# Update-gate low-weight products issued ahead of the low-state wait, with tensor-engine filler work redistributed across the recurrence steps

A Trainium2 kernel in raw Bass, reviewed for correctness before it was run.

## The reference

~~~python
import numpy as np
import jax
import jax.numpy as jnp
def _softmax(x, axis=-1):
    return jax.nn.softmax(x, axis=axis)
def _gelu(x):
    return jax.nn.gelu(x, approximate=True)
def _silu(x):
    return jax.nn.silu(x)
def _sigmoid(x):
    return jax.nn.sigmoid(x)
def _layernorm(x, axis=-1, eps=1e-05):
    m = jnp.mean(x, axis=axis, keepdims=True)
    v = jnp.var(x, axis=axis, keepdims=True)
    return (x - m) / jnp.sqrt(v + eps)
def _scatter_add(tgt, idx, src, axis=0):
    return tgt.at[idx].add(src)
def _segment_sum(src, seg, n):
    return jax.ops.segment_sum(src, seg, n)
kernel_name = 'mk_cond_resid_d4_seqx_r4_186389'
def setup_inputs(seed: int=0):
    np.random.seed(seed)
    _w = jnp.asarray
    def _rec_inputs():
        import jax
        import jax.numpy as jnp
        _rk = jax.random.key(seed)
        x = -0.0002928 + 1 * jax.random.normal(jax.random.fold_in(_rk, 1), (8, 512, 256), jnp.float32)
        _lenS = 512 - jax.random.randint(jax.random.fold_in(_rk, 7), (8,), 0, max(1, 512 // 4) + 1, jnp.int32)
        _lenS2 = 512 - jax.random.randint(jax.random.fold_in(_rk, 8), (8,), 0, max(1, 512 // 4) + 1, jnp.int32)
        cond_1024 = 0.000887014 + 1.03683 * jax.random.normal(jax.random.fold_in(_rk, 11), (8, 256), jnp.float32)
        return (x, cond_1024)
    x, cond_1024 = _rec_inputs()
    def _L0_cond_setup():
        import jax, jax.numpy as jnp
        import numpy as np
        TOP_K = 2
        N_EXPERTS = 8
        N_SHARED = 1
        EPS = 1e-09
        key = jax.random.key(seed)
        ks = jax.random.split(key, 10)
        B, T, d = (2, 512, 256)
        h_s, h_r, E = (512, 128, N_EXPERTS)
        return {'x': jax.random.normal(ks[0], (B, T, d), jnp.float32), 't_emb': jax.random.normal(ks[1], (B, d), jnp.float32), 'router_w': jax.random.normal(ks[2], (E, d), jnp.float32) * 0.01, 'router_t_w': jax.random.normal(ks[3], (E, d), jnp.float32) * 0.01, 'router_bias': jnp.zeros((E,), jnp.float32), 'sw1': jax.random.normal(ks[4], (h_s, d), jnp.float32) * 0.02, 'sw3': jax.random.normal(ks[5], (h_s, d), jnp.float32) * 0.02, 'sw2': jax.random.normal(ks[6], (d, h_s), jnp.float32) * 0.02, 'rw1': jax.random.normal(ks[7], (E, h_r, d), jnp.float32) * 0.02, 'rw2': jax.random.normal(ks[8], (E, d, h_r), jnp.float32) * 0.02}
    _L0_cond_all = _L0_cond_setup()
    _L0_cond_in = {k: v for k, v in _L0_cond_all.items() if k in ('router_w', 'router_t_w', 'router_bias', 'sw1', 'sw3', 'sw2', 'rw1', 'rw2')}
    del _L0_cond_all
    def _L1_cond_setup():
        import jax, jax.numpy as jnp
        import numpy as np
        INV_SQRT2 = 0.7071067811865476
        key = jax.random.key(seed)
        k1, k2, k3, k4 = jax.random.split(key, 4)
        B, N, d = (8, 1024, 256)
        scale = 1.0 / np.sqrt(d)
        return {'v': jax.random.normal(k1, (B, N, d), dtype=jnp.float32), 'q_pool': jax.random.normal(k2, (B, d), dtype=jnp.float32), 'W1': jax.random.normal(k3, (d, d), dtype=jnp.float32) * scale, 'b1': jnp.zeros((d,), dtype=jnp.float32), 'W2': jax.random.normal(k4, (d, d), dtype=jnp.float32) * scale, 'b2': jnp.zeros((d,), dtype=jnp.float32)}
    _L1_cond_all = _L1_cond_setup()
    _L1_cond_in = {k: v for k, v in _L1_cond_all.items() if k in ('W1', 'b1', 'W2', 'b2')}
    del _L1_cond_all
    def _L2_cond_setup():
        import jax, jax.numpy as jnp
        import numpy as np
        RANK = 8
        LN_EPS = 1e-05
        key = jax.random.key(seed)
        ks = jax.random.split(key, 8)
        B, T, D = (16, 256, 256)
        A = 256
        I = 256
        OUT = D * RANK * 4
        s = 0.02
        return {'x': jax.random.normal(ks[0], (B, T, D), jnp.float32), 'ada_emb': jax.random.normal(ks[1], (B, A), jnp.float32), 'base_up': jax.random.normal(ks[2], (D, D), jnp.float32) * s, 'base_down': jax.random.normal(ks[3], (D, D), jnp.float32) * s, 'ln_gamma': jnp.ones((A,), jnp.float32), 'ln_beta': jnp.zeros((A,), jnp.float32), 'W1': jax.random.normal(ks[4], (A, I), jnp.float32) / np.sqrt(A), 'bias1': jnp.zeros((I,), jnp.float32), 'W2': jax.random.normal(ks[5], (I, OUT), jnp.float32) / np.sqrt(I), 'bias2': jnp.zeros((OUT,), jnp.float32)}
    _L2_cond_all = _L2_cond_setup()
    _L2_cond_in = {k: v for k, v in _L2_cond_all.items() if k in ('base_up', 'base_down', 'ln_gamma', 'ln_beta', 'W1', 'bias1', 'W2', 'bias2')}
    del _L2_cond_all
    def _L3_cond_setup():
        import jax, jax.numpy as jnp
        import numpy as np
        B, T, C = (64, 128, 256)
        key = jax.random.key(seed)
        ks = jax.random.split(key, 17)
        s_in = 1.0 / np.sqrt(C)
        def lin(kw, kb, fan_in):
            s = 1.0 / np.sqrt(fan_in)
            W = jax.random.uniform(kw, (C, fan_in), jnp.float32, -s, s)
            b = jax.random.uniform(kb, (C,), jnp.float32, -s, s)
            return (W, b)
        Wxz, bxz = lin(ks[0], ks[1], C)
        Whz, bhz = lin(ks[2], ks[3], C)
        Wxr, bxr = lin(ks[4], ks[5], C)
        Whr, bhr = lin(ks[6], ks[7], C)
        Wxh, bxh = lin(ks[8], ks[9], C)
        Whh, bhh = lin(ks[10], ks[11], C)
        Whq, bhq = lin(ks[12], ks[13], C)
        X = jax.random.normal(ks[14], (B, T, C), jnp.float32)
        h0 = jax.random.normal(ks[15], (B, C), jnp.float32)
        return {'X': X, 'h0': h0, 'Wxz': Wxz, 'bxz': bxz, 'Whz': Whz, 'bhz': bhz, 'Wxr': Wxr, 'bxr': bxr, 'Whr': Whr, 'bhr': bhr, 'Wxh': Wxh, 'bxh': bxh, 'Whh': Whh, 'bhh': bhh, 'Whq': Whq, 'bhq': bhq}
    _L3_cond_all = _L3_cond_setup()
    _L3_cond_in = {k: v for k, v in _L3_cond_all.items() if k in ('Wxz', 'bxz', 'Whz', 'bhz', 'Wxr', 'bxr', 'Whr', 'bhr', 'Wxh', 'bxh', 'Whh', 'bhh', 'Whq', 'bhq')}
    del _L3_cond_all
    return {'x': x, 'cond_1024': cond_1024, 'L0_cond_router_w': _L0_cond_in['router_w'], 'L0_cond_router_t_w': _L0_cond_in['router_t_w'], 'L0_cond_router_bias': _L0_cond_in['router_bias'], 'L0_cond_sw1': _L0_cond_in['sw1'], 'L0_cond_sw3': _L0_cond_in['sw3'], 'L0_cond_sw2': _L0_cond_in['sw2'], 'L0_cond_rw1': _L0_cond_in['rw1'], 'L0_cond_rw2': _L0_cond_in['rw2'], 'L1_cond_W1': _L1_cond_in['W1'], 'L1_cond_b1': _L1_cond_in['b1'], 'L1_cond_W2': _L1_cond_in['W2'], 'L1_cond_b2': _L1_cond_in['b2'], 'L2_cond_base_up': _L2_cond_in['base_up'], 'L2_cond_base_down': _L2_cond_in['base_down'], 'L2_cond_ln_gamma': _L2_cond_in['ln_gamma'], 'L2_cond_ln_beta': _L2_cond_in['ln_beta'], 'L2_cond_W1': _L2_cond_in['W1'], 'L2_cond_bias1': _L2_cond_in['bias1'], 'L2_cond_W2': _L2_cond_in['W2'], 'L2_cond_bias2': _L2_cond_in['bias2'], 'L3_cond_Wxz': _L3_cond_in['Wxz'], 'L3_cond_bxz': _L3_cond_in['bxz'], 'L3_cond_Whz': _L3_cond_in['Whz'], 'L3_cond_bhz': _L3_cond_in['bhz'], 'L3_cond_Wxr': _L3_cond_in['Wxr'], 'L3_cond_bxr': _L3_cond_in['bxr'], 'L3_cond_Whr': _L3_cond_in['Whr'], 'L3_cond_bhr': _L3_cond_in['bhr'], 'L3_cond_Wxh': _L3_cond_in['Wxh'], 'L3_cond_bxh': _L3_cond_in['bxh'], 'L3_cond_Whh': _L3_cond_in['Whh'], 'L3_cond_bhh': _L3_cond_in['bhh'], 'L3_cond_Whq': _L3_cond_in['Whq'], 'L3_cond_bhq': _L3_cond_in['bhq']}
def reference(x, cond_1024, L0_cond_router_w, L0_cond_router_t_w, L0_cond_router_bias, L0_cond_sw1, L0_cond_sw3, L0_cond_sw2, L0_cond_rw1, L0_cond_rw2, L1_cond_W1, L1_cond_b1, L1_cond_W2, L1_cond_b2, L2_cond_base_up, L2_cond_base_down, L2_cond_ln_gamma, L2_cond_ln_beta, L2_cond_W1, L2_cond_bias1, L2_cond_W2, L2_cond_bias2, L3_cond_Wxz, L3_cond_bxz, L3_cond_Whz, L3_cond_bhz, L3_cond_Wxr, L3_cond_bxr, L3_cond_Whr, L3_cond_bhr, L3_cond_Wxh, L3_cond_bxh, L3_cond_Whh, L3_cond_bhh, L3_cond_Whq, L3_cond_bhq):
    import jax
    import jax.numpy as jnp
    def _L0_cond_ref(x, t_emb, router_w, router_t_w, router_bias, sw1, sw3, sw2, rw1, rw2):
        import jax, jax.numpy as jnp
        import numpy as np
        TOP_K = 2
        N_EXPERTS = 8
        N_SHARED = 1
        EPS = 1e-09
        B, T, C = x.shape
        N = B * T
        x_flat = x.reshape(N, C)
        shared_out = jnp.einsum('nh,dh->nd', jax.nn.silu(x_flat @ sw1.T) * (x_flat @ sw3.T), sw2)
        t_bias = t_emb @ router_t_w.T
        t_bias_flat = jnp.broadcast_to(t_bias[:, None, :], (B, T, N_EXPERTS)).reshape(N, N_EXPERTS)
        s = jax.nn.sigmoid((x_flat @ router_w.T + t_bias_flat).astype(jnp.float32))
        sel_scores = s + router_bias
        _, topk_idx = jax.lax.top_k(sel_scores, TOP_K)
        s_sel = jnp.take_along_axis(s, topk_idx, axis=1)
        denom = jnp.sum(s_sel, axis=1, keepdims=True)
        gates = jnp.where(denom > EPS, s_sel / (denom + EPS), 1.0 / TOP_K).astype(x.dtype)
        combine = jnp.sum(gates[:, :, None] * jax.nn.one_hot(topk_idx, N_EXPERTS, dtype=x.dtype), axis=1)
        H = jax.nn.gelu(jnp.einsum('nd,ehd->enh', x_flat, rw1), approximate=False)
        O = jnp.einsum('enh,edh->end', H, rw2)
        routed_out = jnp.einsum('end,ne->nd', O, combine)
        out = (shared_out + routed_out) / (N_SHARED + TOP_K)
        return out.reshape(B, T, C)
    def _L1_cond_ref(v, q_pool, W1, b1, W2, b2):
        import jax, jax.numpy as jnp
        import numpy as np
        INV_SQRT2 = 0.7071067811865476
        B, N, d = v.shape
        h = jax.nn.silu(q_pool @ W1.T + b1)
        gate = jax.nn.sigmoid(h @ W2.T + b2)[:, None, :]
        levels = int(np.log2(N))
        a = v
        details = []
        for _ in range(levels):
            e, o = (a[:, 0::2], a[:, 1::2])
            details.append((e - o) * INV_SQRT2)
            a = (e + o) * INV_SQRT2
        a = a * gate
        for dc in reversed(details):
            dc = dc * gate
            e = (a + dc) * INV_SQRT2
            o = (a - dc) * INV_SQRT2
            n = e.shape[1]
            a = jnp.stack([e, o], axis=2).reshape(B, 2 * n, d)
        return v + a
    def _L2_cond_ref(x, ada_emb, base_up, base_down, ln_gamma, ln_beta, W1, bias1, W2, bias2):
        import jax, jax.numpy as jnp
        import numpy as np
        RANK = 8
        LN_EPS = 1e-05
        B, T, D = x.shape
        R = RANK
        mu = jnp.mean(ada_emb, axis=-1, keepdims=True)
        var = jnp.mean(jnp.square(ada_emb - mu), axis=-1, keepdims=True)
        c = (ada_emb - mu) / jnp.sqrt(var + LN_EPS) * ln_gamma + ln_beta
        h = jax.nn.gelu(c @ W1 + bias1, approximate=False)
        w = h @ W2 + bias2
        a1, b1, a2, b2 = [t.reshape(B, D, R) for t in jnp.split(w, 4, axis=-1)]
        u = jnp.einsum('btd,bdr->btr', x, a2)
        mid = jnp.einsum('btd,dl->btl', x, base_down) + jnp.einsum('btr,blr->btl', u, b2)
        mid = jax.nn.gelu(mid, approximate=False)
        v = jnp.einsum('blr,btl->btr', b1, mid)
        out = jnp.einsum('btl,kl->btk', mid, base_up) + jnp.einsum('bkr,btr->btk', a1, v)
        return x + out
    def _L3_cond_ref(X, h0, Wxz, bxz, Whz, bhz, Wxr, bxr, Whr, bhr, Wxh, bxh, Whh, bhh, Whq, bhq):
        import jax, jax.numpy as jnp
        import numpy as np
        B, T, C = (64, 128, 256)
        Xz = jnp.einsum('btc,hc->tbh', X, Wxz) + bxz
        Xr = jnp.einsum('btc,hc->tbh', X, Wxr) + bxr
        Xh = jnp.einsum('btc,hc->tbh', X, Wxh) + bxh
        def step(H, xs):
            xz, xr, xh = xs
            Z = jax.nn.sigmoid(xz + H @ Whz.T + bhz)
            R = jax.nn.sigmoid(xr + H @ Whr.T + bhr)
            H_tilda = jnp.tanh(xh + R * H @ Whh.T + bhh)
            H_new = Z * H + (1.0 - Z) * H_tilda
            Y = H_new @ Whq.T + bhq
            return (H_new, Y)
        _, Ys = jax.lax.scan(step, h0, (Xz, Xr, Xh))
        return jnp.transpose(Ys, (1, 0, 2))
    x = x + _L0_cond_ref(x, cond_1024, L0_cond_router_w, L0_cond_router_t_w, L0_cond_router_bias, L0_cond_sw1, L0_cond_sw3, L0_cond_sw2, L0_cond_rw1, L0_cond_rw2)
    x = x + _L1_cond_ref(x, cond_1024, L1_cond_W1, L1_cond_b1, L1_cond_W2, L1_cond_b2)
    x = x + _L2_cond_ref(x, cond_1024, L2_cond_base_up, L2_cond_base_down, L2_cond_ln_gamma, L2_cond_ln_beta, L2_cond_W1, L2_cond_bias1, L2_cond_W2, L2_cond_bias2)
    x = x + _L3_cond_ref(x, cond_1024, L3_cond_Wxz, L3_cond_bxz, L3_cond_Whz, L3_cond_bhz, L3_cond_Wxr, L3_cond_bxr, L3_cond_Whr, L3_cond_bhr, L3_cond_Wxh, L3_cond_bxh, L3_cond_Whh, L3_cond_bhh, L3_cond_Whq, L3_cond_bhq)
    return x
_drawn_inputs = setup_inputs
def setup_inputs(seed=0):
    import zlib
    import numpy as np
    out = dict(_drawn_inputs(seed))
    spreads = {'L0_cond_router_bias': (0.0, 0.768),
     'L1_cond_b1': (0.0, 0.8),
     'L1_cond_b2': (0.0, 0.8),
     'L2_cond_ln_gamma': (1.0, 0.2),
     'L2_cond_ln_beta': (0.0, 0.1),
     'L2_cond_bias1': (0.0, 0.1),
     'L2_cond_bias2': (0.0, 0.1)}
    factors = {'L0_cond_router_w': 8.0,
     'L0_cond_router_t_w': 8.0,
     'L0_cond_sw1': 7.049,
     'L0_cond_sw3': 6.947,
     'L0_cond_sw2': 6.848,
     'L0_cond_rw1': 6.133,
     'L0_cond_rw2': 6.005,
     'L2_cond_base_up': 3.933,
     'L2_cond_base_down': 3.835,
     'L3_cond_Wxz': 200.0,
     'L3_cond_bxz': 200.0,
     'L3_cond_Whz': 200.0,
     'L3_cond_bhz': 200.0,
     'L3_cond_Wxr': 200.0,
     'L3_cond_bxr': 64.0,
     'L3_cond_Whr': 64.0,
     'L3_cond_bhr': 64.0,
     'L3_cond_Wxh': 200.0,
     'L3_cond_bxh': 200.0,
     'L3_cond_Whh': 200.0,
     'L3_cond_bhh': 200.0,
     'L3_cond_Whq': 200.0,
     'L3_cond_bhq': 200.0}
    for name, (base, spread) in spreads.items():
        noise = np.random.default_rng([zlib.crc32(name.encode()), seed]).standard_normal(out[name].shape)
        drawn = base * np.exp(spread * noise) if base else spread * noise
        out[name] = jnp.asarray(drawn.astype(out[name].dtype))
    for name, factor in factors.items():
        out[name] = (out[name] * factor).astype(out[name].dtype)
    return out
~~~

## The kernel before

This version passed the check below.

Parts that the change does not touch are left out, as marked.

~~~python
from contextlib import ExitStack
import numpy as np
import concourse.bass as bass
from concourse import mybir
ALU = mybir.AluOpType
ACT = mybir.ActivationFunctionType
F32 = mybir.dt.float32
BF16 = mybir.dt.bfloat16
F16 = mybir.dt.float16
U32 = mybir.dt.uint32
AX_X = mybir.AxisListType.X
AX_XY = mybir.AxisListType.XY
P = 128
B, T, D = 8, 512, 256
KC = D // P
TOK = P
STEPS = TOK // B
BLOCKS = T // STEPS
HS = 512
EXPERTS, HR = 8, 128
RANK = 8
BR = B * RANK
ADAPT = 4 * RANK * D
HPARTS = 2
W_TOP, S_TOP = 14, 12
X_TOP, F_TOP = 14, 14
PARTS = ((0, 0), (0, 1), (1, 0))
SW1, SW3, RW1 = 0, HS, 2 * HS
X_RUN = 4 * KC * len(PARTS)
Y_RUN = KC * KC * len(PARTS)
TURN = 7
WARM = 7
WARM_CN, WARM_SHARED, WARM_GATED = 1, 4, 4
GATE_OPS = 13
QUADS = P // 32
EARLY = 12 * B
Z, R, H = range(3)
PAIRS = ((2, 1), (3, 0))
SPAN = 32
EPS_GATE, EPS_LN = 1e-9, 1e-5
LEAST_PEAK = 2.0 ** -40
EXPONENT_BITS = 0x7F800000
# ... lines 43 to 52 left out
def build(nc, a, out, gates_dram):
    with ExitStack() as ctx:
        def sb(name, shape, dt=F32):
            return ctx.enter_context(nc.sbuf_tensor(name, shape, dt))
        def ps(name, shape=(P, 512), dt=F32):
            return ctx.enter_context(nc.psum_tensor(name, list(shape), dt))
        def sem(name):
            return ctx.enter_context(nc.semaphore(name))
# ... lines 61 to 79 left out
        wrest = sb("wrest", [P, 3, KC, D])
        whp = sb("whp", [P, HPARTS, 3, KC, D], F16)
        wq = sb("wq", [P, KC, D])
        wqp = sb("wqp", [P, HPARTS, KC, D], F16)
# ... lines 84 to 185 left out
        def before(par, s):
            return (par, s - 1) if s else (1 - par, STEPS - 1)
        gate_rh = [ps(f"gate_rh{i}") for i in range(2)]
        gate_z = [ps(f"gate_z{i}") for i in range(2)]
        rh_ps = [t[:, :].rearrange("p (g k t) -> p g k t", g=2, k=KC) for t in gate_rh]
        z_ps = [t[:, :].rearrange("p (a k t) -> p a k t", a=HPARTS, k=KC) for t in gate_z]
        pair_ps = (gate_z[0][:, 0:D], gate_z[0][:, D:2 * D])
        spread_ps = (gate_z[1], gate_rh[1])
# ... lines 194 to 240 left out
        (scores_done, a1_done, a3_done, ex47_done, ex03_done, l0_done,
         u_done, mid_done, v_done, l2_done, y_done,
         score_exp, a1_sig, score_in, gating, sa_done, gs_done, pe47_done, ge47_done, pe03_done, ge03_done,
         x1_done, x2_done, um_done, g2_done, vm_done, x3_done, out_done) = (sem(n) for n in names)
        (r_done, z_done, h_done, rg_done, zg_done, ht_done, rh_hi, rh_all, rh_low, zsum_done, zh_done,
         st_hi, st_all, st_low) = (
            sem(n) for n in ("r_done", "z_done", "h_done", "rg_done", "zg_done", "ht_done", "rh_hi", "rh_all",
                             "rh_low", "zsum_done", "zh_done", "st_hi", "st_all", "st_low"))
        block = ctx.enter_context(nc.Block())
# ... lines 250 to 319 left out
        def _(pool):
            pool.dma_start(ident[:], a["ident"]).then_inc(ident_in, 16)
            pool.dma_start(l1b[:], a["l1b"]).then_inc(l1b_in, 16)
            pool.wait_ge(setup_dve, 3)
            pool.tensor_tensor(lnv[:, 2:3], lnv[:, 0:1], lnv[:, 1:2], ALU.pow).then_inc(setup_pool, 1)
            pool.memset(ah[:], 0.0).then_inc(zeroed, 1)
            def exp_scores(m):
                pool.wait_ge(score_in, count(m, 1))
                pool.tensor_tensor(expn[:], euler[:], score[:], ALU.pow).then_inc(score_exp, 1)
            def fit_sum(m):
                pool.wait_ge(xsum_done, fitted(m))
                pool.tensor_scalar(xsum16[:], xsum[:], LEAST_PEAK, None, ALU.max).then_inc(xsum16_done, 1)
            def fit_back(m, par):
                pool.wait_ge(xpow_done, fitted(m))
                pool.tensor_scalar(undo[:, par, 1:2], xpow[:], fback[:], None, ALU.mult).then_inc(undo_done, 1)
                pool.wait_ge(undo_done, fitted(m, 3) - 2)
                pool.tensor_scalar(undo[:, par, 0:1], undo[:, par, 1:2], 0.5, None, ALU.mult).then_inc(undo_done, 1)
                pool.tensor_tensor(undo[:, par, 2:3], undo[:, par, 1:2], undo[:, par, 1:2], ALU.mult).then_inc(undo_done, 1)
            pool.memset(euler[:], float(np.e)).then_inc(setup_pool, 1)
            pool.wait_ge(setup_pool, 2)
            exp_scores((0, 0))
            pool.wait_ge(gating, 1)
            exp_scores((0, 1))
            pool.wait_ge(gating, GATE_OPS + 1)
            exp_scores((0, 2))
            pool.wait_ge(w_scaled, 6)
            pool.tensor_tensor(whp[:, 1], wrest[:], whp[:, 0], ALU.subtract).then_inc(split_w, 1)
            fit_sum((0, 2))
            pool.wait_ge(scales_done, 2)
            fit_back((0, 2), 0)
            pool.wait_ge(qsum_done, 1)
            pool.tensor_scalar(qsum16[:], qsum[:], LEAST_PEAK, None, ALU.max).then_inc(qsum16_done, 1)
            def body(m, par, has_y, has_l23, has_l0, has_router):
                if has_router:
                    fit_sum(later(m, 3))
                    exp_scores(later(m, 3))
                    fit_back(later(m, 3), 1 - par)
            blocks(body)
        @block.tensor
        def _(pe):
            def mm(o, w, x, start, stop):
                return pe.matmul(o, w, x, start=start, stop=stop, skip_group_check=True)
            def mm_loaded(o, w, x, start, stop):
                return pe.add_instruction(mybir.InstMatmult(
                    start_tensor_calc=start, stop_tensor_calc=stop, tile_size=(P, P), tile_position=(0, 0),
                    bass_skip_group_check=True, ldweights=False, name=nc.get_next_instruction_name(),
                    engine=mybir.EngineType.PE, ins=[pe.lower_ap(x), pe.lower_ap(w, for_matmul_weights=True)],
                    outs=[pe.lower_ap(o)]))
            def scores(m, par, slot=0):
                pe.wait_ge(x_in[par], pair_count(m, 16))
                for k in range(KC):
                    i = mm(score_ps[slot], xt[:, par, k], rw[:, k], k == 0, k == KC - 1)
                return i
            def up_chunks(ps_, w, par, chunks, done, last):
                for c in chunks:
                    for k in range(KC):
                        i = mm(ps_[:, c % 4 * TOK:(c % 4 + 1) * TOK], w[:, k, c * P:(c + 1) * P], xt[:, par, k],
                               k == 0, k == KC - 1)
                if last:
                    i.then_inc(done, 1)
            def x_products(m2, par, lo, hi):
                for n in range(lo, hi):
                    run, at = divmod(n, X_RUN)
                    c, at = divmod(at, KC * len(PARTS))
                    k, part = divmod(at, len(PARTS))
                    wpart, xpart = PARTS[part]
                    p_, base, done = ((A1, SW1, a1_done), (A3, SW3, a3_done), (E47, RW1 + HS, ex47_done),
                                      (A1, RW1, ex03_done))[run]
                    if n == 0:
                        if m2[1] == 2:
                            pe.wait_ge(upw_done, 4)
                        pe.wait_ge(xlo_done, fitted(m2))
                    if n == 3 * X_RUN:
                        pe.wait_ge(sa_done, count(m2, 1))
                    i = mm(p_[:, c * TOK:(c + 1) * TOK], upw[:, wpart, k, base + c * P:base + (c + 1) * P],
                           x16[:, par, xpart, k], at == 0, at == KC * len(PARTS) - 1)
                    if n % X_RUN == X_RUN - 1:
                        i.then_inc(done, 1)
                return i
            def sum_x(m, slot=0):
                pe.wait_ge(xsum16_done, fitted(m))
                mm(xsum_ps[slot], ones16[:], xsum16[:], True, True).then_inc(xtot_done, 1)
            def sum_q():
                pe.wait_ge(qsum16_done, 1)
                mm(qsum_ps, ones16[:], qsum16[:], True, True).then_inc(qtot_done, 1)
            def l0_out(half, kind, chunks, start=False, done=None):
                for n, c in enumerate(chunks):
                    w = sw2 if kind == "s" else rw2
                    g = gs[:, c * TOK:(c + 1) * TOK] if kind == "s" else ge[:, c // 4, c % 4 * TOK:(c % 4 + 1) * TOK]
                    i = mm(l0_ps[:, half], w[:, c, half * P:(half + 1) * P], g, start and n == 0, False)
                if done is not None:
                    i.then_inc(done, 1)
            def mid_base(m, halves_=range(KC)):
                for half in halves_:
                    for k in range(KC):
                        if half == 0:
                            pe.wait_ge(x2_done, count(m, KC, k + 1 - KC))
                        mm(mid_ps[:, half], down[:, k, half * P:(half + 1) * P], x2[:, k],
                           half == 0 and k == 0, False)
            def low_in_rank(x, start=False):
                for k in range(KC):
                    i = mm(low_ps, a2b1[:, k], x[:, k], start and k == 0, k == KC - 1)
                return i
            def mid_low(m):
                pe.wait_ge(um_done, count(m, 1))
                for half in range(KC):
                    i = mm(mid_ps[:, half], low[:, 1, half * P:(half + 1) * P], um[:], False, True)
                i.then_inc(mid_done, 1)
            def up_base(m, halves_=range(KC), start=False):
                for half in halves_:
                    for k in range(KC):
                        i = mm(mid_ps[:, half], up[:, k, half * P:(half + 1) * P], g2[:, k],
                           start and half == 0 and k == 0, False)
                return i
            def up_low(m):
                pe.wait_ge(vm_done, count(m, 1))
                for half in range(KC):
                    i = mm(mid_ps[:, half], low[:, 1, half * P:(half + 1) * P], vm[:], False, True)
                i.then_inc(l2_done, 1)
            def project_part(par, lo, hi):
                for n in range(lo, hi):
                    at, k = divmod(n, KC)
                    g, half = (R, Z, H)[at // KC], at % KC
                    o = z_ps[par][:, 0, half] if g == Z else rh_ps[par][:, g - 1, half]
                    i = mm(o, wx[:, g, k, half * P:(half + 1) * P], x3[:, par, k], False, False)
                return i
            def y_products(m, par, lo, hi):
                if m[1] == 0 and lo == 0:
                    pe.wait_ge(wq_low, KC)
                for n in range(lo, hi):
                    half, at = divmod(n, KC * len(PARTS))
                    k, part = divmod(at, len(PARTS))
                    wpart, spart = PARTS[part]
                    i = mm(y_ps[:, half].rearrange("p (s b) -> p s b", b=B), wqp[:, wpart, k, half * P:(half + 1) * P],
                           state[:, par, :, k, :, 1 - spart], at == 0, at == KC * len(PARTS) - 1)
                if hi == Y_RUN:
                    i.then_inc(y_done, 1)
            def last_y(lo, hi):
                at = slice(lo * B, hi * B)
                for n, (wpart, spart) in enumerate(((0, 0), (1, 0), (0, 1))):
                    if spart == 1:
                        pe.wait_ge(st_low, STEPS * (BLOCKS - 1) + hi + 1)
                    for half in range(KC):
                        for k in range(KC):
                            i = mm(y_ps[:, half, at].rearrange("p (s b) -> p s b", b=B),
                                   wqp[:, wpart, k, half * P:(half + 1) * P], state[:, 1, lo:hi, k, :, 1 - spart],
                                   n == 0 and half == 0 and k == 0, n == 2 and k == KC - 1)
                i.then_inc(y_done, 1)
            def load_first(g, wpart):
                pe.ldweights(whp[:, wpart, g, 0, 0:P])
            def recur(p_, g, wpart, view, part, last=None, loaded=False):
                for half in range(KC):
                    for k in range(KC):
                        put = mm_loaded if loaded and half == 0 and k == 0 else mm
                        i = put(p_[:, half], whp[:, wpart, g, k, half * P:(half + 1) * P], view[:, k, part], False,
                               last is not None)
                if last is not None:
                    i.then_inc(last, 1)
            def update_gate(par, now, old):
                for wpart in range(HPARTS):
                    for half in range(KC):
                        for k in range(KC):
                            i = mm(z_ps[par][:, :, half, now].rearrange("p a c -> p c a"), whp[:, wpart, Z, k, half * P:(half + 1) * P],
                                   old[:, k], False, wpart == HPARTS - 1)
                return i
            def first_reset_gate():
                pr = rh_ps[0][:, 0, :, 0:B]
                parts = state[:, 1, STEPS - 1].rearrange("p k b a -> p k a b")
                pe.wait_ge(st_hi, 1)
                pe.wait_ge(st_low, 1)
                pe.wait_ge(split_w, 1)
                pe.wait_ge(seeded, 1)
                recur(pr, R, 0, parts, 1)
                recur(pr, R, 1, parts, 1)
                recur(pr, R, 0, parts, 0)
            def first_step():
                experts_03_chunk((0, 1), 1, 0)
                pe.wait_ge(x3_done, 1)
                pe.wait_ge(wx_scaled, 1)
                project_part(0, 0, 4).then_inc(r_done, 1)
                pe.wait_ge(wx_scaled, 2)
                pe.wait_ge(seeded, 2)
                project_part(0, 4, 8)
                update_gate(0, slice(0, B), state[:, 1, STEPS - 1]).then_inc(z_done, 1)
                pe.wait_ge(wx_scaled, 3)
                pe.wait_ge(rg_done, 1)
                project_part(0, 8, 12)
            def step(m, par, s):
                n = step_count(m, s)
                if n == 1:
                    first_step()
                    return
                now = slice(s * B, (s + 1) * B)
                pr = rh_ps[par][:, 0, :, now]
                bp, bs = before(par, s)
                old = state[:, bp, bs]
                parts = old.rearrange("p k b a -> p k a b")
                load_first(R, 0)
                pe.wait_ge(st_hi, n)
                recur(pr, R, 0, parts, 1, loaded=True)
                recur(pr, R, 1, parts, 1)
                load_first(R, 0)
                pe.wait_ge(st_low, n)
                recur(pr, R, 0, parts, 0, r_done, loaded=True)
                update_gate(par, now, old).then_inc(z_done, 1)
            def step_end(m, par, s):
                n = step_count(m, s)
                ph = rh_ps[par][:, 1, :, s * B:(s + 1) * B]
                load_first(H, 0)
                pe.wait_ge(rh_hi, n)
                recur(ph, H, 0, rhp, 0, loaded=True)
                recur(ph, H, 1, rhp, 0)
                load_first(H, 0)
                pe.wait_ge(rh_low, n)
                recur(ph, H, 0, rhp, 1, h_done, loaded=True)
            def set_bits(t):
                return mm(t[:, :], zeros[:, 0:P], zeros[:], True, True)
            def keep_busy(times):
                for n in range(times):
                    mm(A1[:, :], zeros[:, 0:P], zeros[:], True, True)
            def experts_03_chunk(m, par, c):
                if c == 0:
                    pe.wait_ge(sa_done, count(m, 1))
                    pe.wait_ge(xpow_done, 1)
                up_chunks(A1, rw1, par, range(c, c + 1), ex03_done, c == 3)
            def between_z_h(m, par, s, has_y, has_l23, has_l0, has_router):
                m1, m2 = later(m, 1), later(m, 2)
                q = 1 - par
                if has_y and s == 0:
                    y_products(later(m, -1), q, 0, 9)
                if has_l0:
                    if m[1] < 0 and s == 10:
                        experts_03_chunk(m2, par, 2)
                    if m[1] >= 0:
                        for at, lo, hi in ((1, 11, 20), (9, 52, 61), (10, 75, 84)):
                            if s == at:
                                x_products(m2, par, lo, hi)
                    if s == 11:
                        if has_router:
                            pe.wait_ge(xpow_done, fitted(later(m, 3)))
                        pe.wait_ge(gs_done, count(m2, 1))
                        l0_out(0, "s", (0, 1), start=True)
                    if s == 12:
                        l0_out(1, "s", (1, 2))
                    if s == 13:
                        l0_out(0, "r", (6, 7))
                    if s == 14:
                        l0_out(1, "r", (6, 7))
                        pe.wait_ge(ge03_done, count(m2, 1))
                    if s == 15:
                        l0_out(0, "r", (3,))
                        l0_out(1, "r", (0,))
                if has_l23:
                    if s == 2:
                        mid_base(m1, (1,))
                    if s == 3:
                        mid_low(m1)
                    if s == 4:
                        pe.wait_ge(g2_done, count(m1, 1))
                        low_in_rank(g2, start=True)
                    if s == 5:
                        pe.wait_ge(vm_done, count(m1, 1))
                        up_base(m1, (1,))
                    if s == 7:
                        project_part(q, 3, 5)
                    if s == 8:
                        project_part(q, 8, 10)
                if has_router and s == 6:
                    scores(later(m, 3), 1 - par).then_inc(scores_done, 1)
                if m[1] == BLOCKS - 2 and (s in (1, 6) or s > 8) or m[1] == BLOCKS - 1 and s > 0:
                    keep_busy(2)
            def between_steps(m, par, s, has_y, has_l23, has_l0, has_router):
                m1, m2 = later(m, 1), later(m, 2)
                q = 1 - par
                if has_y and s == 0:
                    y_products(later(m, -1), q, 9, Y_RUN)
                if has_l0:
                    if m[1] < 0 and s in (9, 10):
                        experts_03_chunk(m2, par, 2 * (s - 9) + 1)
                    if m[1] >= 0:
                        for at, lo, hi in ((0, 0, 11), (1, 20, 24), (2, 24, 28), (3, 28, 42), (4, 42, 46), (5, 46, 48),
                                           (8, 48, 52), (9, 61, 75), (10, 84, 96)):
                            if s == at:
                                x_products(m2, par, lo, hi)
                    if s == 11:
                        l0_out(0, "s", (2, 3))
                        l0_out(1, "s", (0,))
                    if s == 12:
                        l0_out(1, "s", (3,))
                        pe.wait_ge(ge47_done, count(m2, 1))
                        l0_out(0, "r", (4, 5))
                    if s == 13:
                        l0_out(1, "r", (4, 5))
                    if s == 14:
                        l0_out(0, "r", (0, 1, 2))
                    if s == 15:
                        l0_out(1, "r", (1, 2, 3), done=l0_done)
                        if m[1] < 0:
                            sum_q()
                if has_l23:
                    if s == 1:
                        mid_base(m1, (0,))
                    if s == 2:
                        low_in_rank(x2).then_inc(u_done, 1)
                    if s == 4:
                        up_base(m1, (0,)).then_inc(v_done, 1)
                    if s == 5:
                        up_low(m1)
                    if s == 6:
                        pe.wait_ge(x3_done, count(m1, 1))
                        pe.wait_ge(seeded, 2 * (m1[1] + 1))
                        project_part(q, 0, 3)
                    if s == 7:
                        if has_router:
                            sum_x(later(m, 3))
                        project_part(q, 5, 8)
                    if s == 8:
                        project_part(q, 10, 12)
                if m[1] == BLOCKS - 2 and (s > 8 or s in (3,)) or m[1] == BLOCKS - 1 and s > 0 and s != 5:
                    keep_busy(3)
                if m[1] == BLOCKS - 1 and s == 5:
                    pe.wait_ge(ysb_done, BLOCKS - 1)
                    last_y(0, EARLY // B)
                if m[1] == BLOCKS - 2 and s in (0, 5, 8):
                    keep_busy(1)
            def body(m, par, has_y, has_l23, has_l0, has_router):
                for s in range(STEPS):
                    step(m, par, s)
                    between_z_h(*filling(m, s))
                    step_end(m, par, s)
                    between_steps(*filling(m, s))
            def shared_up(m, par):
                pe.wait_ge(l0w_in, 16)
                up_chunks(A1, sw1, par, range(4), a1_done, True)
            def gated_up(m, par):
                pe.wait_ge(l0w3_in, 16)
                up_chunks(A3, sw3, par, range(4), a3_done, True)
            def experts_47(m, par):
                pe.wait_ge(l0r_in, 16)
                up_chunks(E47, rw1, par, range(4, 8), ex47_done, True)
            def experts_03(m, par):
                pe.wait_ge(sa_done, count(m, 1))
                up_chunks(A1, rw1, par, range(0, 4), ex03_done, True)
            def spread(m):
                pe.wait_ge(gating, count(m, GATE_OPS))
                for group in (1, 0):
                    for e in range(4):
                        i = mm(spread_ps[group][:, e * TOK:(e + 1) * TOK],
                               comb[:, 4 * group + e:4 * group + e + 1].to_broadcast([P, P]), ident[:], True, True)
                    i.then_inc(spread_done, 1)
            def out_shared(m):
                pe.wait_ge(gs_done, count(m, 1))
                pe.wait_ge(l0o_in, 32)
                l0_out(0, "s", (0, 1, 2, 3), start=True)
                l0_out(1, "s", (0, 1, 2, 3))
            def out_47(m):
                pe.wait_ge(ge47_done, count(m, 1))
                l0_out(0, "r", (4, 5, 6, 7))
                l0_out(1, "r", (4, 5, 6, 7))
            def out_03(m):
                pe.wait_ge(ge03_done, count(m, 1))
                l0_out(0, "r", (0, 1, 2, 3))
                l0_out(1, "r", (0, 1, 2, 3), done=l0_done)
            def adapt(p, part):
                slot = PAIRS[p][part]
                pe.wait_ge(ad2_in[slot], 16)
                for r in range(2):
                    shift = SPAN - B - (2 * part + r) * B
                    for k in range(KC):
                        for t in range(QUADS):
                            at = (slot * RANK + 2 * t + r) * D
                            i = mm(pair_ps[p][t * SPAN:(t + 1) * SPAN], ah[:, k, shift:shift + SPAN],
                                   aw2[:, k, at:at + D], part == 0 and r == 0 and k == 0, part == 1 and r == 1 and k == KC - 1)
                i.then_inc(adapt_pe, 1)
            m0, m1 = (0, 0), (0, 1)
            def warm(times):
                for n in range(times):
                    mm(gate_rh[0][:, :], zeros[:, 0:P], zeros[:], True, True)
            pe.wait_ge(blank, 1)
            warm(WARM)
            pe.wait_ge(cond_in, 32)
            pe.wait_ge(l0_in, 32)
            for k in range(KC):
                i = mm(A1[:, 0:EXPERTS], cond_tok[:, k], rtw[:, k], k == 0, k == KC - 1)
            i.then_inc(setup_pe, 1)
            scores(m0, 0).then_inc(scores_done, 1)
            warm(WARM_CN)
            pe.wait_ge(ident_in, 16)
            pe.wait_ge(ready_dve, 1)
            for k in range(KC):
                i = mm(E5[:, k * B:(k + 1) * B], cn[:, k * P:(k + 1) * P], ident[0:B, 0:B], True, True)
            i.then_inc(setup_pe, 1)
            warm(WARM_SHARED)
            pe.wait_ge(setup_dve, 4)
            shared_up(m0, 0)
            warm(WARM_GATED)
            gated_up(m0, 0)
            scores(m1, 1, 1).then_inc(scores_done, 1)
            pe.wait_ge(l1_in, 16)
            for half in range(KC):
                for k in range(KC):
                    i = mm(gate_rh[0][:, half * B:(half + 1) * B], l1w1[:, k, half * P:(half + 1) * P], condT[:, k],
                           k == 0, k == KC - 1)
            i.then_inc(setup_pe, 1)
            spread(m0)
            experts_47(m0, 0)
            experts_03(m0, 0)
            pe.wait_ge(ready_dve, 3)
            pe.wait_ge(l1w2_in, 16)
            for half in range(KC):
                for k in range(KC):
                    i = mm(gate_rh[0][:, half * B:(half + 1) * B], l1w2[:, k, half * P:(half + 1) * P], l1h[:, k],
                           k == 0, k == KC - 1)
            i.then_inc(setup_pe, 1)
            out_shared(m0)
            pe.wait_ge(ad_in, 16)
            pe.wait_ge(score_in, 2)
            for half in range(KC):
                for k in range(KC):
                    i = mm(gate_z[0][:, half * B:(half + 1) * B], aw1[:, k, half * P:(half + 1) * P], cT[:, k],
                           k == 0, k == KC - 1)
            i.then_inc(setup_pe, 1)
            out_47(m0)
            pe.wait_ge(ahead_in, 16)
            for k in range(KC):
                i = mm(score_ps[0], xahead[:, k], rw[:, k], k == 0, k == KC - 1)
            i.then_inc(scores_done, 1)
            out_03(m0)
            set_bits(gate_rh[1])
            set_bits(gate_z[1]).then_inc(bits_set, 1)
            pe.wait_ge(setup_dve, 8)
            pe.wait_ge(peaks_dve, 6)
            mm(gate_rh[0][0:5, 0:P], peak[:], ident[:], True, True).then_inc(peaks_pe, 1)
            shared_up(m1, 1)
            pe.wait_ge(peaks_dve, 8)
            mm(gate_rh[0][:, P:P + 5], ones4[:], peakd[:], True, True).then_inc(peaks_pe, 1)
            pe.wait_ge(zeroed, 1)
            pe.wait_ge(setup_act, 3)
            adapt(0, 0)
            adapt(0, 1)
            gated_up(m1, 1)
            pe.wait_ge(low_dve, 1)
            for k in range(KC):
                i = mm(gate_rh[0][:, k * P:(k + 1) * P], low[:, 0, k * P:(k + 1) * P], ident[:], True, True)
            i.then_inc(lowT_pe, 1)
            pe.wait_ge(l2_in, 16)
            mid_base(m0)
            pe.wait_ge(score_in, 3)
            up_chunks(E47, rw1, 1, range(4, 5), ex47_done, False)
            pe.wait_ge(ready_dve, 4)
            low_in_rank(x2).then_inc(u_done, 1)
            set_bits(gate_rh[0]).then_inc(bits_set, 1)
            up_chunks(E47, rw1, 1, range(5, 6), ex47_done, False)
            pe.wait_ge(sa_done, 2)
            sum_x((0, 2), 1)
            adapt(1, 0)
            up_chunks(E47, rw1, 1, range(6, 8), ex47_done, True)
            pe.wait_ge(low_dve, 2)
            mid_low(m0)
            pe.wait_ge(g2_done, 1)
            pe.wait_ge(gs_done, 2)
            for k in range(KC):
                i = mm(A3[:, 0:TOK], a2b1[:, k], g2[:, k], k == 0, k == KC - 1)
            i.then_inc(v_done, 1)
            adapt(1, 1)
            pe.wait_ge(up_in, 16)
            up_base(m0, start=True)
            pe.wait_ge(vm_done, 1)
            pe.wait_ge(low_dve, 3)
            up_low(m0)
            set_bits(gate_z[0]).then_inc(bits_set, 1)
            first_reset_gate()
            pe.wait_ge(x_in[0], 32)
# ... lines 793 to 797 left out
        def _(act):
# ... lines 799 to 808 left out
            def split_x(m, par):
                act.wait_ge(xfit_done, fitted(m))
                func(x16[:, par, 0], xt[:, par], ACT.Copy, scale=xfit[:]).then_inc(xhi_done, 1)
            def out_rows(m, hi=TOK):
                act.wait_ge(y_done, count(m, 1))
                for half in range(KC):
                    i = func(ysb[:, half, 0:hi], y_ps[:, half, 0:hi], ACT.Identity, scale=yscale[:],
                             bias=bq[:, half:half + 1])
                i.then_inc(ysb_done, 1)
# ... lines 818 to 875 left out
            def body(m, par, has_y, has_l23, has_l0, has_router):
                for s in range(STEPS):
                    n = step_count(m, s)
                    now = slice(s * B, (s + 1) * B)
                    act.wait_ge(r_done, n)
                    func(rg[:], rh_ps[par][:, 0, :, now], ACT.Tanh, scale=tanh_scale[R]).then_inc(rg_done, 1)
                    bp, bs = before(par, s)
                    act.wait_ge(st_all, n)
# ... lines 884 to 886 left out
                    act.wait_ge(h_done, n)
                    func(hin[:, :, :, 0], rh_ps[par][:, 1, :, now], ACT.Tanh, scale=tanh_scale[H]).then_inc(ht_done, 1)
                    after(*filling(m, s))
            act.dma_start(rtw[:], a["rtw"]).then_inc(l0_in, 16)
# ... lines 891 to 927 left out
            for g in range(3):
                func(whp[:, 0, g], wh[:, g], ACT.Copy, scale=wscale[:, g:g + 1]).then_inc(w_scaled, 1)
            act.wait_ge(scales_done, 2)
            func(upw[:, 0, :, SW1:SW1 + HS], sw1[:], ACT.Copy, scale=fscale[:]).then_inc(upw_hi, 1)
# ... lines 932 to 954 left out
        def _(dve):
# ... lines 956 to 959 left out
            def gate_op(m, k):
                if k == 0:
                    dve.wait_ge(score_exp, count(m, 1))
                    i = dve.tensor_scalar(exp1[:], expn[:], 1.0, None, ALU.add)
                else:
                    dve.wait_ge(gating, count(m, GATE_OPS, k - GATE_OPS))
                if k in (3, 4):
# ... lines 967 to 1082 left out
            def finish_l2(m, par):
                dve.wait_ge(l2_done, count(m, 1))
                dve.scalar_tensor_tensor(x3[:, par], x2[:], 2.0, mid_ps, ALU.mult, ALU.add).then_inc(x3_done, 1)
            def y_add(m, par, hi=TOK):
                dve.wait_ge(ysb_done, count(m, 1))
                if m[1] > 0:
                    dve.wait_ge(stored, count(m, 16, -16))
                dve.tensor_tensor(osb[:, :, 0:hi], ysb[:, :, 0:hi], x3[:, par, :, 0:hi], ALU.add).then_inc(out_done, 1)
            def early(m, par, s, has_y, has_l23, has_l0, has_router):
                m1, m2, m3 = later(m, 1), later(m, 2), later(m, 3)
# ... lines 1093 to 1146 left out
            def body(m, par, has_y, has_l23, has_l0, has_router):
                for s in range(STEPS):
                    n = step_count(m, s)
                    bp, bs = before(par, s)
                    old = hist[:, bp, bs, :, :, 1]
                    new = hist[:, par, s]
                    early(*filling(m, s))
                    dve.wait_ge(rg_done, n)
                    dve.scalar_tensor_tensor(rhp[:, :, 0], rg[:], 1.0, old, ALU.add, ALU.mult).then_inc(rh_hi, 1)
                    dve.scalar_tensor_tensor(rh[:], rg[:], 1.0, old, ALU.add, ALU.mult).then_inc(rh_all, 1)
                    z_now = z_ps[par][:, :, :, s * B:(s + 1) * B]
                    dve.wait_ge(z_done, n)
                    dve.tensor_reduce(zsum[:], z_now.rearrange("p a k c -> p k c a"), AX_X, ALU.add).then_inc(zsum_done, 1)
                    dve.wait_ge(rh_all, n)
# ... lines 1161 to 1317 left out
def kernel(**inputs):
# ... lines 1319 to 1330 left out
    arrays = {
# ... lines 1332 to 1352 left out
        "iota": np.tile(np.arange(EXPERTS, dtype=np.float32), (P, 1)),
        "own": np.stack([((rows_[:, None] % B == tok[None] % B) & (rows_[:, None] // (2 * B) % 2 == part)).astype(np.float32)
                         for part in range(2)], 1),
    }
    nc = _bacc.Bacc("TRN2", target_bir_lowering=False, num_devices=1)
    feeds, handles = {}, {}
    for name, v in arrays.items():
        v = np.ascontiguousarray(v)
        feeds[f"in_{name}"] = v
        handles[name] = nc.dram_tensor(f"in_{name}", v.shape, mybir.dt.from_np(v.dtype), kind="ExternalInput").ap()
    out = nc.dram_tensor("out_0", (P, KC, T * B), F32, kind="ExternalOutput").ap()
    gates_dram = nc.dram_tensor("gates_t", (P, 32), F32).ap()
# ... lines 1365 to 1369 left out
~~~

## The change

The change shortens the tensor-engine work that follows the `st_low` wait in each recurrence step. For half 0 of the update gate, the low-weight by high-state products are issued by `update_gate_first` as soon as `st_hi` arrives, and the negligible low-by-low term is dropped there. The filler work (`x_products`, `project_part`, `sum_x`) is spread again over the slots of steps 0 to 10, so that each slot better fits the time the tensor engine spends waiting. Two expert products and the `sum_x` matmul move into step 6, which relieves steps 7 and 8.

~~~diff
--- before.py
+++ after.py
@@ -474,11 +474,14 @@
                         i = put(p_[:, half], whp[:, wpart, g, k, half * P:(half + 1) * P], view[:, k, part], False,
                                last is not None)
                 if last is not None:
                     i.then_inc(last, 1)
-            def update_gate(par, now, old):
+            def update_gate_first(par, now, old):
+                for k in range(KC):
+                    mm(z_ps[par][:, 0, 0, now], whp[:, 1, Z, k, 0:P], old[:, k, :, 1], False, False)
+            def update_gate(par, now, old, low_halves=range(KC)):
                 for wpart in range(HPARTS):
-                    for half in range(KC):
+                    for half in range(KC) if wpart == 0 else low_halves:
                         for k in range(KC):
                             i = mm(z_ps[par][:, :, half, now].rearrange("p a c -> p c a"), whp[:, wpart, Z, k, half * P:(half + 1) * P],
                                    old[:, k], False, wpart == HPARTS - 1)
                 return i
@@ -517,12 +520,13 @@
                 load_first(R, 0)
                 pe.wait_ge(st_hi, n)
                 recur(pr, R, 0, parts, 1, loaded=True)
                 recur(pr, R, 1, parts, 1)
+                update_gate_first(par, now, old)
                 load_first(R, 0)
                 pe.wait_ge(st_low, n)
                 recur(pr, R, 0, parts, 0, r_done, loaded=True)
-                update_gate(par, now, old).then_inc(z_done, 1)
+                update_gate(par, now, old, (1,)).then_inc(z_done, 1)
             def step_end(m, par, s):
                 n = step_count(m, s)
                 ph = rh_ps[par][:, 1, :, s * B:(s + 1) * B]
                 load_first(H, 0)
@@ -550,9 +554,9 @@
                 if has_l0:
                     if m[1] < 0 and s == 10:
                         experts_03_chunk(m2, par, 2)
                     if m[1] >= 0:
-                        for at, lo, hi in ((1, 11, 20), (9, 52, 61), (10, 75, 84)):
+                        for at, lo, hi in ((1, 10, 20), (9, 50, 60), (10, 73, 83)):
                             if s == at:
                                 x_products(m2, par, lo, hi)
                     if s == 11:
                         if has_router:
@@ -580,11 +584,11 @@
                     if s == 5:
                         pe.wait_ge(vm_done, count(m1, 1))
                         up_base(m1, (1,))
                     if s == 7:
-                        project_part(q, 3, 5)
+                        project_part(q, 2, 4)
                     if s == 8:
-                        project_part(q, 8, 10)
+                        project_part(q, 7, 9)
                 if has_router and s == 6:
                     scores(later(m, 3), 1 - par).then_inc(scores_done, 1)
                 if m[1] == BLOCKS - 2 and (s in (1, 6) or s > 8) or m[1] == BLOCKS - 1 and s > 0:
                     keep_busy(2)
@@ -596,10 +600,10 @@
                 if has_l0:
                     if m[1] < 0 and s in (9, 10):
                         experts_03_chunk(m2, par, 2 * (s - 9) + 1)
                     if m[1] >= 0:
-                        for at, lo, hi in ((0, 0, 11), (1, 20, 24), (2, 24, 28), (3, 28, 42), (4, 42, 46), (5, 46, 48),
-                                           (8, 48, 52), (9, 61, 75), (10, 84, 96)):
+                        for at, lo, hi in ((0, 0, 10), (1, 20, 24), (2, 24, 28), (3, 28, 41), (4, 41, 45), (5, 45, 48),
+                                           (6, 48, 50), (9, 60, 73), (10, 83, 96)):
                             if s == at:
                                 x_products(m2, par, lo, hi)
                     if s == 11:
                         l0_out(0, "s", (2, 3))
@@ -627,15 +631,15 @@
                         up_low(m1)
                     if s == 6:
                         pe.wait_ge(x3_done, count(m1, 1))
                         pe.wait_ge(seeded, 2 * (m1[1] + 1))
-                        project_part(q, 0, 3)
-                    if s == 7:
+                        project_part(q, 0, 2)
                         if has_router:
                             sum_x(later(m, 3))
-                        project_part(q, 5, 8)
+                    if s == 7:
+                        project_part(q, 4, 7)
                     if s == 8:
-                        project_part(q, 10, 12)
+                        project_part(q, 9, 12)
                 if m[1] == BLOCKS - 2 and (s > 8 or s in (3,)) or m[1] == BLOCKS - 1 and s > 0 and s != 5:
                     keep_busy(3)
                 if m[1] == BLOCKS - 1 and s == 5:
                     pe.wait_ge(ysb_done, BLOCKS - 1)
~~~

## The check

The check is the build for the chip, then a run in the instruction-level simulator with its race detector on. The run must end, and the outputs must be finite and agree with the reference within bounds. The ways it can end:

A. it passes
B. a data race: two accesses to the same memory (SBUF, PSUM or DRAM) that nothing orders, a PSUM bank conflict among them
C. a semaphore race: a wait that different increments can meet, or an increment or clear that is not ordered with a wait and can change what the wait sees
D. deadlock or hang: instructions wait on each other for ever, whether the build finds the cycle, the simulator stops, or the run times out
E. NaN or inf turns up in an output or on the way
F. wrong values: finite, but they differ from the reference by more than the check allows
G. a read of memory that was never written or still holds another tile's data, or an access out of bounds
H. the build refuses the kernel: no space, an operand or instruction that the hardware rules do not allow, or a check of the builder such as low-precision accumulation
I. the chip stops the program with an error

## The review, before the run

**Update gate, operands.** Index 1 of the last state axis is the high part, because `recur(pr, R, 0, parts, 1)` runs after `st_hi`. `old[:, k, :, 1]` is therefore ready when `update_gate_first` runs. Its output `z_ps[par][:, 0, 0, now]` is [P, B], and `zsum` adds over `a`, so placing the product at `a = 0` is right. Half 0 loses only low×low, about 2^-22 relative, which the reset gate already drops.

**Update gate, flags and weights.** Half 0 no longer gets a stop. `l0_out` and `first_step` already produce regions read without one, so this is safe. `update_gate_first` stands before the second `load_first(R, 0)`, so the preloaded weights survive for `mm_loaded`. `first_step` keeps the default halves and remains complete.

**Update gate, bank order.** The vector engine reads the z bank for `zsum` of the previous step. The new state depends on that sum, so `st_hi` at `n` follows the read. The early write into the bank is ordered.

**Counts.**
- `project_part` covers 0-2, 2-4, 4-7, 7-9, 9-12, each once and in order.
- `x_products` covers 0-10, 10-20, 20-24, 24-28, 28-41, 41-45, 45-48, 48-50, 50-60, 60-73, 73-83, 83-96. All 96 are issued once, and the increments at 23, 47, 71 and 95 remain.
- `z_done` still rises once per step.

**`sum_x` at step 6.** The wait on `xpow_done` before `l0_out(0, "s", (0, 1), start=True)` suggests that slot 0 of `xsum_ps` shares the bank of `l0_ps` and `mid_ps`. `sum_x` now follows the `x3_done` wait, so the last read of `mid_ps` is over. It needs `xsum16_done` one step sooner. That could hang only if `xsum` is made in step 7 after a wait for that step's matmuls; those lines are left out.

**E47 at step 6, the least trusted place.** The definition of `score_ps` is left out, but the startup code locates slot 0. The scores of block (0, 2) go to `score_ps[0]` only after `out_47(m0)` has waited for `ge47_done`. Then `pe.wait_ge(score_in, 3)` stands directly before `up_chunks(E47, rw1, 1, range(4, 5), ...)`. Between those scores and that wait, the code writes A1, A3, both `gate_rh`, both `gate_z` and the `mid_ps` bank. E47 is the bank left over, so slot 0 very probably lies there.

In the steady loop, `scores(later(m, 3), 1 - par)` uses slot 0 in `between_z_h` at s = 6. The old schedule wrote E47 next at s = 8 (`(8, 48, 52)`). By then the vector engine had passed two more steps, and its semaphores ordered the score read before the write.

The new entry `(6, 48, 50)` writes E47 in `between_steps` of the same step. Product 48 is run 2, c = 0, with start set, into columns 0:128. `x_products` waits only at n = 0 and n = 72, so nothing guards n = 48. Between the scores and this write, the tensor engine waits only for `rh_hi` and `rh_low` of step 6 in `step_end`. The `x3_done` wait comes after the products.

The score read needs `scores_done`, which comes after `z_done` of step 6. On the vector engine `rh_low` appears to follow `zsum` at once. A score read before `rh_low` would stall the critical path, so it most likely sits later in step 6 or in step 7. No semaphore then orders that read before the write.

If the columns overlap, this is a write-after-read race on the scores. If they are disjoint, it is still a tensor write against a read in one bank, which the Trainium skill's PSUM page says must be guarded by bank and quadrant. It would first occur in block 0, where `m[1] >= 0` and the router work for block 3 is active. In time order, the scores could also be overwritten and misroute experts, but the race detector should speak first.

**Other hazards.** No new tile, shape or dtype appears, and no memory is read unwritten.

Chances: A 0.20, B 0.62, C 0.02, D 0.07, E 0.01, F 0.06, G 0.01, H 0.01, I 0.00.

Forecast: B

## The result

The version failed with a data race.

~~~text
PsumBankConflict: PSUM bank conflict (core 0): DVE READ(bank2) and the earlier PE WRITE(bank2) both use PSUM bank 6, partitions 0-31, and nothing orders them: the earlier instruction is PE instruction #830 and engine DVE is only synchronized with PE instructions through #828. Two engines may not access one 2048-byte PSUM bank within the same 32-partition quadrant at the same time, reads included and whether or not their bytes overlap (here partitions 0-127 on PE and 0-127 on DVE): the bank is one single-ported RAM per partition and the hardware does not arbitrate. On trn2 the NEFF runs to completion and NRT reports TRAINIUM_NC_ERROR_TYPE_PSUM_COLLISION (NRT_EXEC_COMPLETED_WITH_ERR, code 1004), a colliding read can return corrupted data and a colliding Activation or DVE write is mostly dropped; measured for every pairing of a PE write, an Activation read or write and a DVE read or write in one block, clean across quadrants and across banks. Order the two with a semaphore wait, or put them on different banks. (neuron-cc's scheduler fences such pairs, in a pass concourse does not run; Tile serializes the accesses to each PSUM bank.)
Prior Instruction I-1663 :  PE Matmult out=[dt.float32@bank2_set:[[512, 128], [1, 128]]] in=[dt.float16@x16_set+256:[[1024, 128], [1, 128]], dt.float16@upw_set+1536:[[8192, 128], [1, 128]]] start_tensor_calc=False stop_tensor_calc=False tile_size=(128, 128) tile_position=(0, 0) 
Current Instruction I-32283 : DVE TensorScalarPtr wait:S[scores_done]>=4 out=[dt.float32@score_set:[[8, 128], [1, 8]]] in=[dt.float32@bank2_set+256:[[512, 128], [1, 8]], -1, dt.float32@tbias_set:[[8, 128], [1, 8]]] op0=AluOpType.mult reverse0=False op1=AluOpType.subtract reverse1=False apply_transpose=False is_tensor_scalar_addr=False is_scalar_tensor_tensor=True is_tensor_tensor_scan=False negate_second_output=False  update:S[score_in]++1
  Fil
~~~

## The repair

A later version passed the same check. Against the failing version:

~~~diff
--- before.py
+++ after.py
@@ -583,34 +583,38 @@
                         low_in_rank(g2, start=True)
                     if s == 5:
                         pe.wait_ge(vm_done, count(m1, 1))
                         up_base(m1, (1,))
                     if s == 7:
                         project_part(q, 2, 4)
                     if s == 8:
                         project_part(q, 7, 9)
                 if has_router and s == 6:
-                    scores(later(m, 3), 1 - par).then_inc(scores_done, 1)
+                    scores(later(m, 3), 1 - par)
                 if m[1] == BLOCKS - 2 and (s in (1, 6) or s > 8) or m[1] == BLOCKS - 1 and s > 0:
                     keep_busy(2)
             def between_steps(m, par, s, has_y, has_l23, has_l0, has_router):
                 m1, m2 = later(m, 1), later(m, 2)
                 q = 1 - par
                 if has_y and s == 0:
                     y_products(later(m, -1), q, 9, Y_RUN)
                 if has_l0:
                     if m[1] < 0 and s in (9, 10):
                         experts_03_chunk(m2, par, 2 * (s - 9) + 1)
                     if m[1] >= 0:
                         for at, lo, hi in ((0, 0, 10), (1, 20, 24), (2, 24, 28), (3, 28, 41), (4, 41, 45), (5, 45, 48),
-                                           (6, 48, 50), (9, 60, 73), (10, 83, 96)):
+                                           (9, 60, 73), (10, 83, 96)):
                             if s == at:
                                 x_products(m2, par, lo, hi)
+                    if s == 6:
+                        i = x_products(m2, par, 48, 50)
+                        if has_router:
+                            i.then_inc(scores_done, 1)
                     if s == 11:
                         l0_out(0, "s", (2, 3))
                         l0_out(1, "s", (0,))
                     if s == 12:
                         l0_out(1, "s", (3,))
                         pe.wait_ge(ge47_done, count(m2, 1))
                         l0_out(0, "r", (4, 5))
                     if s == 13:
                         l0_out(1, "r", (4, 5))
~~~

## Which parts matter

Each of these was run through the same check:

- only the part of the repair at lines 592 to 592 (from `scores(later(m, 3), 1 - par).then_inc(scores_done, 1)`) of the failing version: deadlocked ("DeadlockException: Deadlock detected! / simulate(): machine quiescent with 71 timeline(s) still parked — deadlock: /   core 0 I-1698: parked on SemWait { wait: SyncWait { sync_type: semaphore, id: 209, ant_name: Some("rh_hi"), wait_mode: sem_ge_imm, wait_value: Some(15), wait_reg: None }, receive_overhead_ns: 29 }")
- only the part of the repair at lines 605 to 608 (from `(6, 48, 50), (9, 60, 73), (10, 83, 96)):`) of the failing version: failed with a data race, as before

## Why

The fault is the new table entry `(6, 48, 50)` in `between_steps`. It stands beside an unchanged increment, `scores(later(m, 3), 1 - par).then_inc(scores_done, 1)`, in `between_z_h` of the same filler step.

The tool names the tensor-engine write by its operands. `X_RUN` is 4 · 2 · 3 = 24, so product 49 is run 2, chunk 0, k = 0, part 1. That part is `(0, 1)`: the high weights times the low part of x.

Its weights start at `RW1 + HS` = 1024 + 512 = 1536, which matches `upw_set+1536`. With parity 0, the low part of x lies at 256 in a row of 1024, which matches `x16_set+256`. Its start flag is False because `at` is 1. The earlier instruction is therefore product 49, writing columns 0:128 of `bank2_set`, which is `E47`.

The other access is the vector engine's score read at `bank2_set+256`, eight columns wide, with the wait `S[scores_done]>=4`. Startup raises `scores_done` three times, so the fourth increment is the first one from the loop.

On the tensor engine the order in filler step 6 is: the scores, with the increment; `step_end`; then products 48 and 49. `x_products` waits only at n = 0 and n = 72. The scores' increment therefore allows the read while no wait holds the two products back until the read is done, and nothing makes the read wait for them.

The message says the vector engine was synchronized through #828 and the write was #830. If the two products are #829 and #830, #828 is the last matmul of `step_end`, the one that raises `h_done`. The read would then come after the vector engine had waited for that step's result.

The columns are disjoint, so no score is overwritten. Product 48 has its start flag set, which clears bits and not data. The conflict is the shared bank. Before the change, product 48 ran at s = 8, after the tensor engine had waited for `rh_hi` in two more steps.

The repair keeps products 48 and 49 in the same place and moves the increment. The scores no longer raise `scores_done`; `i.then_inc(scores_done, 1)` on product 49 does. The Trainium skill's page "TensorE: Matmul & The Clock Gate" says matmuls complete in program order, so this increment covers the scores and both products. The next `E47` write is product 50 at s = 9. By then `step_end` has waited for `rh_hi` of later steps, which the vector engine raises after the read. This is a real ordering, not a silenced check.

The part runs show that both halves are needed:

- **Only the first half.** Nothing raises `scores_done` a fourth time. On the tensor engine the scores come first and a later `step_end` waits for `rh_hi` to reach 15. On the vector engine the read that needs `scores_done` of 4 must then stand before the 15th `rh_hi` increment. The vector engine stops at the read and the tensor engine waits for it.
- **Only the second half.** The old increment remains and still releases the read too early, so the race stays.

Taking the entry out of the table changes no order; it only gives the code a handle on product 49. The update-gate split, the `sum_x` move and the `project_part` ranges have nothing to do with the fault: the repair leaves them alone and passes.

Putting products 48 and 49 back at s = 8 should also restore the order (not run). The evidence does not show the exact source line of the score read.

## On a chip

Harm on a chip is possible: the Trainium skill's page "PSUM — Partial Sum Buffer" says the hardware does not arbitrate a tensor-engine write and a vector-engine read in one bank and quadrant, even at disjoint columns. An overlap ends with status 1004 and can corrupt the read, which here feeds the expert routing. Whether the two would overlap in time on a chip was not run.

## The review in hindsight

The forecast was right and named the place. Two steps decided it. The first located slot 0 of `score_ps` in `E47` by elimination, from the `score_in` wait in front of `up_chunks(E47, rw1, 1, range(4, 5), ...)`; the tool's `bank2_set+256` confirms it. The second counted the waits of `x_products` and found none at n = 48, so that between the scores and the write only `rh_hi` and `rh_low` of step 6 stand. The placing of the read, "later in step 6 or in step 7", fits the synchronization the tool reports.

The review left open whether the columns overlap, and added that "the scores could also be overwritten and misroute experts". The tool puts the scores at columns 256 to 263, while products 48 and 49 are chunk 0 and write 0:128, so no overwrite takes place here. The location of the scores is among the left-out lines, so this is no fault of the review.

The doubt about `sum_x` did not come true, the review was right to clear the update gate, and the repaired version keeps both changes.

## What to carry to other kernels

When filler matmuls are moved earlier, list the PSUM bank each one writes and find the last access to that bank by each other engine; check that the writing engine still waits, before the write, for something raised after that access. Do this by bank, not by columns: here columns 0:128 and 256:264 were enough for a conflict. Where the write must come first, the reader's semaphore can be raised by the last of those writes instead of by the matmul that makes the data. Here the old increment had to go, as the run with only the second half of the repair showed, and the next write to the bank must still wait for the read.
